# A change to a kernel

A Trainium2 kernel in raw Bass. Each change is traced through the code before it is run; then its result is given, and at the end why.

## The inputs

From the reference program:

~~~python
kernel_name = 'mk_gnn_preln_d4_gnn_r32_c6fd5d'
~~~

The reference program's inputs, by name, type and shape:

~~~text
x: float32 [3125, 64]
src: int32 [103125]
dst: int32 [103125]
edge_attr_64: float32 [103125, 64]
edge_attr_64_n2: float32 [103125, 64]
edge_type_8: int32 [103125]
edge_weight: float32 [103125]
L0_gnn_W_self: float32 [2, 64, 64]
L0_gnn_W_neigh: float32 [2, 64, 64]
L0_gnn_b_neigh: float32 [2, 64]
L1_gnn_a_mu0: float32 [64]
L1_gnn_a_ls0: float32 [64]
L1_gnn_a_mu1: float32 [64]
L1_gnn_a_ls1: float32 [64]
L1_gnn_W0: float32 [64, 64]
L1_gnn_b0: float32 [64]
L1_gnn_W1: float32 [64, 64]
L1_gnn_b1: float32 [64]
L2_gnn_W1l: float32 [64, 320]
L2_gnn_b1l: float32 [320]
L2_gnn_W1r: float32 [64, 320]
L2_gnn_b1r: float32 [320]
L2_gnn_att1: float32 [5, 64]
L2_gnn_bias1: float32 [64]
L2_gnn_W2l: float32 [64, 320]
L2_gnn_b2l: float32 [320]
L2_gnn_W2r: float32 [64, 320]
L2_gnn_b2r: float32 [320]
L2_gnn_att2: float32 [5, 64]
L2_gnn_bias2: float32 [64]
L2_gnn_Wfc: float32 [64, 64]
L2_gnn_bfc: float32 [64]
L3_gnn_W1: float32 [8, 64, 64]
L3_gnn_Q1: float32 [8, 64, 4]
L3_gnn_K1: float32 [8, 64, 4]
L3_gnn_b1: float32 [64]
L3_gnn_W2: float32 [8, 64, 64]
L3_gnn_Q2: float32 [8, 64, 4]
L3_gnn_K2: float32 [8, 64, 4]
L3_gnn_b2: float32 [64]
~~~

## The kernel

This version passes the check below. Parts that the changes do not touch are left out, as marked.

~~~python
import concourse.bass as bass
from concourse import mybir
from concourse.alu_op_type import AluOpType as ALU
from contextlib import ExitStack
F32 = mybir.dt.float32
BF16 = mybir.dt.bfloat16
I32 = mybir.dt.int32
ACT = mybir.ActivationFunctionType
AX = mybir.AxisListType.X
P = 128
N = 3125
E = 103125
D = 64
BN = 125
NB = N // BN
C = 128
NCH = 832
NT = 7
NS = NT * P
EP = 125
HALF = 8
K = 4
U = K * HALF
TURNS = NCH // U
GROUPS = NCH // HALF
PAIR = 2 * HALF
# ... lines 27 to 31 left out
BANK = 512
R = 8
HA = 5
HR = 4
# ... lines 36 to 38 left out
SLOPE = 0.2
# ... lines 40 to 42 left out
def build(nc, io, out):
    ctx = ExitStack()
    with ctx:
        phase = [0]
        def sb(name, shape, dt=F32, stack=ctx, side=None):
            return stack.enter_context(nc.sbuf_tensor(f"{name}_{phase[0]}", shape, dt, side=side))
        def pb(name, shape, dt=F32, stack=ctx):
            return stack.enter_context(nc.psum_tensor(f"{name}_{phase[0]}", shape, dt))
        def sem(name):
            return ctx.enter_context(nc.semaphore(name))
# ... lines 53 to 64 left out
        X = sb("X", [BN, NB, D])
        H = sb("H", [BN, NB, D])
        ident = sb("ident", [P, P])
# ... lines 68 to 73 left out
        att_bc = sb("att_bc", [P, 2, HA * D])
# ... lines 75 to 94 left out
        def link(ins):
            steps[0] += 1
            ins.then_inc(dve_step, 1)
            nc.vector.wait_ge(dve_step, steps[0])
# ... lines 99 to 118 left out
        with st:
# ... lines 120 to 158 left out
            over = sb("over", [P, NT, C], F32, st)
# ... lines 160 to 163 left out
            with nc.Block() as block:
# ... lines 165 to 217 left out
                def _(pool):
# ... lines 219 to 229 left out
                    for t in range(NT):
                        for h in range(2):
                            pool.indirect_dma_start(
                                got[:, t, h, :, :].rearrange("p a k -> p (a k)"), None,
                                meta.rearrange("r a k -> r (a k)"),
                                bass.IndirectOffsetOnAxis(ridx[:, h, t:t + 1], 0)).then_inc(s_got, 16)
# ... lines 236 to 358 left out
        class Counted:
            def __init__(self, name, credit=0):
                self.sem, self.base, self.credit = sem(name), 0, credit
            def at(self, n):
                return self.base + self.credit + n
            def over(self, n):
                self.base += self.credit + n
        NW = 5
# ... lines 367 to 373 left out
        def norm(act, dve, part_of, st_tiles, scale=None):
# ... lines 375 to 381 left out
            link(v.tensor_reduce(mean[:, :], X[:, :, :], AX, ALU.add))
            link(v.tensor_scalar(mean[:, :], mean[:, :], 1.0 / D, None, ALU.mult))
            link(v.tensor_tensor(cen[:, :, :], X[:, :, :], mean[:, :].unsqueeze(2).to_broadcast([BN, NB, D]), ALU.subtract))
            link(v.tensor_tensor(sq[:, :, :], cen[:, :, :], cen[:, :, :], ALU.mult))
            link(v.tensor_reduce(var[:, :], sq[:, :, :], AX, ALU.add))
# ... lines 387 to 391 left out
            for g in range(NB // NW):
                some = slice(NW * g, NW * (g + 1))
                v.scalar_tensor_tensor(H[:, some, :], cen[:, some, :], 0.0, var[:, some].unsqueeze(2).to_broadcast([BN, NW, D]),
# ... lines 395 to 446 left out
        gathered = [Counted(f"gathered_{k}") for k in range(K)]
        stashed = [Counted(f"stashed_{k}", 16) for k in range(K)]
        loaded = [Counted(f"loaded_{k}") for k in range(K)]
        onehots_in = [Counted(f"onehots_loaded_{k}") for k in range(K)]
        narrow_copied = Counted("narrow_onehots_copied")
        attr_loaded = [Counted(f"attr_loaded_{k}") for k in range(K)]
        msg_made = Counted("messages_made", 2)
        onehot_made = Counted("onehots_made")
        chunk_done = Counted("chunks_done", U)
        narrow_made = Counted("narrow_onehots_made")
# ... lines 457 to 463 stand in the diff
        pool_seen = sem("pool_saw_rows_free")
        sp_seen = sem("sp_saw_stash")
        pe_seen = sem("pe_saw_fetched_rows")
        act_seen = sem("scalar_saw_rows")
        def blocks_of(chunk, n, row=None, most=NB - 1):
            return nc.values_load_multi_w_load_instructions(
                (rows[0:1, 0, :] if row is None else row)[:, bass.ds(chunk, n)], engines=[mybir.EngineType.PE], min_val=0, max_val=most,
                skip_runtime_bounds_check_because="blocks are counted below NB")[1]
        def group_of(k):
            return slice(HALF * k, HALF * (k + 1))
        def chunks_free(engine, i, k):
            engine.wait_ge(chunk_done.sem, chunk_done.at((i - 1) * U + HALF * (k + 1)))
        def rows_free(pool, i, k):
            chunks_free(pool, i, k)
            pool.sem_inc(pool_seen, 1)
            pool.wait_ge(stashed[k].sem, stashed[k].at(16 * i))
        def keep_index(act, IDX, index, i, k):
            nc.scalar.activation(IDX[:, k, :], index[:, bass.ds(i * U + HALF * k, HALF)], ACT.Copy).then_inc(index_kept.sem, 1)
        def gather_loop(pool, G, width, table, IDX, free, count=HALF):
            with pool.Fori(0, TURNS) as i:
                for k in range(K):
                    free(pool, i, k)
                    pool.sem_inc(pool_seen, 1)
                    pool.wait_ge(index_kept.sem, index_kept.at(K * i + k + 1))
                    pool.sem_inc(pool_seen, 1)
                    for q in range(count):
                        pool.indirect_dma_start(G[:, HALF * k + q, 0:width], None, table,
                                                bass.IndirectOffsetOnAxis(IDX[:, k, q:q + 1], 0)
                                                ).then_inc(gathered[k].sem, 16)
        def make_onehots(S, i, k, pos):
            return nc.vector.tensor_tensor(
                S[:, group_of(k), :], pos[:, 0:BN].unsqueeze(1).to_broadcast([P, HALF, BN]),
                dloc[:, bass.ds(i * U + HALF * k, HALF)].unsqueeze(2).to_broadcast([P, HALF, BN]), ALU.is_equal)
        def load_onehots(sp, S, i, k):
            sp.dma_start(S[:, group_of(k), :].rearrange("p c d -> p (c d)"),
                         onehots_dram[bass.ds(K * i + k, 1), :, :].rearrange("o p r -> (o p) r")).then_inc(onehots_in[k].sem, 16)
        def zero_sums(ps, zero, banks):
            for k in range(banks):
                nc.tensor.matmul(ps[:, k * BANK:(k + 1) * BANK], zero[:, 0:P], zero[:, :], start=True, stop=True)
        def sum_chunk(ps_sum, S, j, M, width, at):
            return nc.tensor.matmul(ps_sum[0:BN, bass.ds(at, width)], S[:, j, :], M,
                                    start=False, stop=True, skip_group_check=True)
# ... lines 506 to 516 left out
        def dense(cat, k, pieces, take, before=None, after=None, sp_program=None, between=None, act_between=None, also=None, slices=None):
            phase[0] += 1
            es = ExitStack()
            with es:
                catT = sb("catT", [P, 2, P], F32, es)
                ps_t = pb("ps_t", [P, 2, BANK], F32, es)
                ps_o = pb("ps_o", [P, 2, 2, BANK], F32, es)
                with nc.Block() as block:
                    @block.vector
                    def _(dve):
# ... lines 527 to 532 left out
                        dve.sem_inc(dense_ready.sem, 1)
                        for b in range(NB):
                            if slices is not None and b % NW == 0 and b + NW < NB:
                                slices(dve, b // NW + 1)
                                dve.sem_inc(dense_ready.sem, 1)
# ... lines 538 to 541 left out
                        if after is not None:
                            dve.wait_ge(taken_b.sem, taken_b.at(NB))
                            after(dve)
                            dve.sem_inc(after_done.sem, 1)
                    @block.tensor
                    def _(pe):
                        pe.wait_ge(dense_ready.sem, dense_ready.at(1))
                        def turn(b):
# ... lines 550 to 553 left out
                            nc.tensor.transpose(ps_t[0:k, b % 2, 0:BN], cat[:, b, :], ident[0:BN, 0:BN]).then_inc(turned_b.sem, 1)
# ... lines 555 to 609 left out
        def load_low_row(sp, LR, i, k, fetch=FETCH):
# ... lines 611 to 625 left out
        def make_low_onehots(dve, LR, OT, HI, ids, i, k, fetch=FETCH, fifths=None):
# ... lines 627 to 629 left out
            v.tensor_tensor(OT[0:BN, k, :, :, :], LR[0:BN, k, :].rearrange("p (g e) -> p g e", e=P).unsqueeze(2).to_broadcast([BN, fetch, FIVE, P]),
                            ids[0:BN, 0:FIVE].unsqueeze(1).unsqueeze(3).to_broadcast([BN, fetch, FIVE, P]), ALU.is_equal).then_inc(low_made.sem, 1)
# ... lines 632 to 634 left out
        def pick_rows(dve, HI, BR, ps_G, G, i, k, fetch=FETCH, rows_of=None):
# ... lines 636 to 644 left out
            for g in range(fetch):
                dve.wait_ge(row_picked.sem, row_picked.at(fetch * n + g - 1))
                dve.wait_ge(bank_made.sem, bank_made.at(fetch * n + g + 1))
                v.tensor_tensor(BR[:, (fetch * k + g) % 2, :, :], ps_G[:, (fetch * k + g) % 2, 0:D * FIVE].rearrange("p (f b) -> p f b", b=FIVE),
                                HI[:, k, g, :].unsqueeze(1).to_broadcast([P, D, FIVE]), ALU.mult).then_inc(bank_picked.sem, 1)
                dve.wait_ge(bank_picked.sem, bank_picked.at(fetch * n + g + 1))
                v.tensor_reduce(dest[:, g, :], BR[:, (fetch * k + g) % 2, :, :], AX, ALU.add).then_inc(row_picked.sem, 1)
# ... lines 652 to 659 left out
        def weighted_sums(CAT, inv_deg, has, hist):
            phase[0] += 1
            es = ExitStack()
            with es:
                IDX = sb("index", [P, K, HALF], I32, es)
                W = sb("weights", [P, K, HALF], F32, es)
                G = sb("gathered_rows", [P, U, D], F32, es)
# ... lines 667 to 689 left out
                with nc.Block() as block:
                    @block.sync
                    def _(sp):
# ... lines 693 to 699 left out
                        for k in range(K):
                            sp.wait_ge(stashed[k].sem, stashed[k].at(16 * TURNS))
# ... lines 702 to 705 left out
                    def _(act):
                        for k in range(K):
                            keep_index(act, IDX, src_all, 0, k)
                        with act.Fori(0, TURNS) as i:
                            for k in range(K):
                                n = K * i + k
                                if hist:
                                    act.wait_ge(onehot_made.sem, onehot_made.at(n + 1))
                                    act.dma_start(onehots_dram[bass.ds(n, 1), :, :].rearrange("o p r -> (o p) r"),
                                                  S[:, group_of(k), :].rearrange("p c d -> p (c d)")).then_inc(stashed[k].sem, 16)
                                else:
# ... lines 717 to 719 left out
                                    act.wait_ge(stashed[k].sem, stashed[k].at(16 * i))
                                    nc.scalar.activation(ST[0:BN, group_of(k), :], ps_T[0:BN, :, :], ACT.Copy).then_inc(turned_copied.sem, 1)
                                    act.wait_ge(turned_copied.sem, turned_copied.at(n + 1))
                                    act.dma_start(turned_dram[bass.ds(n, 1), :, :].rearrange("o p r -> (o p) r"),
                                                  ST[0:BN, group_of(k), :].rearrange("p c s -> p (c s)")).then_inc(stashed[k].sem, 16)
# ... lines 725 to 779 left out
                    def _(pe):
# ... lines 781 to 789 left out
                        def turn(i, last_turn):
                            for k in range(K):
# ... lines 792 to 802 left out
                                if hist:
                                    pe.wait_ge(onehot_made.sem, onehot_made.at(n + 1))
                                    for j in range(HALF * k, HALF * (k + 1)):
                                        nc.tensor.matmul(ps_hist[0:BN, 0:NB], Lo[:, j, :], Hi[:, j, :], start=False, stop=True,
                                                         skip_group_check=True)
# ... lines 808 to 816 left out
                        if hist:
                            nc.tensor.matmul(ps_hist[:, 0:1], zero[:, 0:P], zero[:, 0:1], start=False, stop=True,
                                             skip_group_check=True).then_inc(finished, 1)
                        else:
                            nc.tensor.matmul(ps_sum[:, 3 * BANK + 3 * P:4 * BANK], zero[:, 0:P], zero[:, 0:P], start=False, stop=True,
                                             skip_group_check=True).then_inc(finished, 1)
# ... lines 823 to 831 left out
        def attribute_sums(AGG, attr, mu, spread, norm_in):
            phase[0] += 1
            es = ExitStack()
            with es:
                IDX = sb("index", [P, K, HALF], I32, es)
                G = sb("gathered_rows", [P, U, D], F32, es)
# ... lines 838 to 853 left out
                with nc.Block() as block:
# ... lines 855 to 914 left out
                    def _(pe):
# ... lines 916 to 936 left out
                        nc.tensor.matmul(ps_sum[:, 3 * BANK + 3 * P:4 * BANK], zero[:, 0:P], zero[:, 0:P], start=False, stop=True,
                                         skip_group_check=True).then_inc(finished, 1)
# ... lines 939 to 1008 left out
        def segments_phase():
            phase[0] += 1
            es = ExitStack()
            with es:
# ... lines 1013 to 1023 left out
                with nc.Block() as block:
                    @block.vector
                    def _(dve):
                        v = nc.vector
                        link(v.tensor_copy(ends[:, 0, :, :], key[:, :, 0].unsqueeze(2).to_broadcast([P, NT, HA])))
                        v.tensor_copy(ends[:, 1, :, :], key[:, :, C - 1].unsqueeze(2).to_broadcast([P, NT, HA])).then_inc(ends_made, 1)
# ... lines 1030 to 1048 left out
                        dve.sem_inc(links_made, 1)
# ... lines 1050 to 1052 left out
                        dve.sem_inc(masks_made, 1)
# ... lines 1054 to 1095 left out
        def softmax_phase(SCORE, heads, leaky, with_self, masks):
            phase[0] += 1
            es = ExitStack()
            with es:
# ... lines 1100 to 1115 left out
                with nc.Block() as block:
# ... lines 1117 to 1149 left out
                    def _(act):
# ... lines 1151 to 1161 left out
                        for n, (place, _, _) in enumerate(leaving):
                            act.wait_ge(sm_turned_out.sem, sm_turned_out.at(n + 1))
                            nc.scalar.activation(SCORE[:, :, place], ps_t[:, n % 2, 0:NS], ACT.Copy).then_inc(sm_copied_out.sem, 1)
                    @block.vector
                    def _(dve):
# ... lines 1167 to 1177 left out
                        def carries(to_right, mask, link_mask, op0, op1, start):
                            n = done[0] = done[0] + 1
                            dve.sem_inc(sm_ends_made.sem, 1)
# ... lines 1181 to 1190 left out
                            dve.sem_inc(sm_carry_made.sem, 1)
# ... lines 1192 to 1207 left out
                        for h in range(heads):
                            dve.wait_ge(sm_copied_in.sem, sm_copied_in.at(h + 1))
                            if leaky:
                                link(v.scalar_tensor_tensor(A[:, h, :], A[:, h, :], SLOPE, A[:, h, :], ALU.mult, ALU.max))
# ... lines 1212 to 1251 left out
                sm_exp_asked.over(2 if with_self else heads)
                if with_self:
                    sm_exp_made.over(2)
                for c in (sm_ends_made, sm_ends_turned, sm_carry_made, sm_carry_turned):
                    c.over(len(rounds))
        mult_made = Counted("products_made")
        act_multiplied = Counted("products_of_scalar")
        last_added = Counted("last_heads_added")
# ... lines 1260 to 1272 stand in the diff
        def stash_group(queue, G, width, stash, i, k):
            queue.wait_ge(gathered[k].sem, gathered[k].at(16 * HALF * (i + 1)))
            queue.sem_inc(sp_seen if width > 2 * D else act_seen, 1)
            queue.dma_start(stash[bass.ds(K * i + k, 1), :, :].rearrange("o p r -> (o p) r"),
                            G[:, group_of(k), 0:width].rearrange("p c f -> p (c f)")).then_inc(stashed[k].sem, 16)
        def pair_scores(SCORE, XR, l, masks):
            phase[0] += 1
            FA = HA * D
            GW = FA + HA
            PW = FA + 2 * HA
            QD = 4
            QT = U // QD
            PT = U // 2
            ZB = 4
            es = ExitStack()
            with es:
                IDX = sb("index", [P, K, HALF], I32, es)
                G = sb("gathered_rows", [P, U, GW], F32, es)
# ... lines 1291 to 1300 stand in the diff
                        def turn(i, last_turn):
                            for k in range(K):
                                stash_group(sp, G, GW, stash_a, i, k)
# ... lines 1304 to 1310 stand in the diff
                            load_turned(sp, ST, 0, k)
                        load_masks(sp, masks)
                        with sp.Fori(0, TURNS - 1) as i:
                            turn(i, False)
                        turn(TURNS - 1, True)
                        for k in range(K):
                            sp.wait_ge(stashed[k].sem, stashed[k].at(16 * TURNS))
# ... lines 1318 to 1330 stand in the diff
                                n = PT * i + m
# ... lines 1332 to 1344 stand in the diff
                            keep_index(act, IDX, src_all, 0, k)
                        def widen(i, m):
                            i, m = i + m // PT, m % PT
                            j = 2 * m
                            if m % 4 == 0:
                                act.wait_ge(loaded[m // 4].sem, loaded[m // 4].at(16 * i + 16))
# ... lines 1351 to 1358 stand in the diff
                                if m % 4 == 3:
                                    act.wait_ge(gathered[m // 4].sem, gathered[m // 4].at(16 * HALF * (i + 1)))
                                    keep_index(act, IDX, src_all, i + 1, m // 4)
                        for m in range(4):
                            widen(0, m)
                        with act.Fori(0, TURNS - 1) as i:
                            turn(i, False)
                        turn(TURNS - 1, True)
# ... lines 1367 to 1406 stand in the diff
                for c in (*loaded, *stashed):
# ... lines 1408 to 1418 stand in the diff
            ONE = 1
            LAST_J = HALF - ONE
            es = ExitStack()
            with es:
                IDX = sb("index", [P, K, HALF], I32, es)
                G = sb("gathered_rows", [P, U, FR], F32, es)
                ST = sb("onehots_turned", [P, U, P], BF16, es)
                T1 = sb("onehots_type", [P, K, HALF, 3 * R], F32, es)
                PQ = sb("picked", [P, K, HALF, 3 * R, HR], F32, es)
                thrice = sb("types_thrice", [P, 3 * R], F32, es)
                RED = sb("query_scores", [P, K, HALF, HR], F32, es)
# ... lines 1430 to 1440 left out
                ps_Q = pb("ps_Q", [P, 2, BANK], F32, es)
                ps_G = pb("ps_G", [P, 2, BANK], F32, es)
                ps_W = pb("ps_W", [P, 2 * BANK], F32, es)
                ps_X = pb("ps_X", [P, BANK], F32, es)
                ids = pb("ps_ids", [P, BANK], F32, es)
                by_type = w3[:, l, :, :].rearrange("i r f -> i f r")
                keys_by_type = wkq[:, l, 0, :, :].rearrange("i r h -> i h r")
                with nc.Block() as block:
                    @block.sync
                    def _(sp):
                        def turn(i, last_turn):
                            for k in range(K):
                                chunks_free(sp, i, k)
                                load_turned(sp, ST, i, k)
                                if not last_turn:
# ... lines 1456 to 1462 left out
                        for c in stashed:
                            sp.wait_ge(c.sem, c.at(16 * TURNS))
                    @block.gpsimd
                    def _(pool):
                        gather_loop(pool, G, FR, rel_table, IDX, rows_free, LAST_J)
                    @block.tensor
                    def _(pe):
                        def turn_rows(i, k):
# ... lines 1471 to 1473 left out
                            pe.sem_inc(pe_seen, 1)
                            pe.wait_ge(rows_kept.sem, rows_kept.at(n))
                            pe.sem_inc(pe_seen, 1)
                            nc.tensor.transpose(ps_X[0:D, 0:P], XF[:, k % 2, :], ident[:, :]).then_inc(rows_turned.sem, 1)
# ... lines 1478 to 1484 left out
                        def turn(i, last_turn):
                            for k in range(K):
                                n = K * i + k
                                if k % 2 == 0:
                                    at = blocks_of(i * U + HALF * k, PAIR)
                                pe.wait_ge(loaded[k].sem, loaded[k].at(16 * i + 16))
                                pe.wait_ge(mult_made.sem, mult_made.at(n))
                                for q in range(HALF):
                                    j = HALF * k + q
                                    last = nc.tensor.matmul(ps_Q[:, q // QH, q % QH * QW:(q % QH + 1) * QW], ST[0:BN, j, :],
                                                            XQ[:, bass.ds(at[j % PAIR] * QW, QW)], start=True, stop=True)
                                last.then_inc(dest_made.sem, 1)
                                if not (last_turn and k + 1 >= K):
# ... lines 1498 to 1502 left out
                        for c in (chunk_done, *stashed, bank_picked, row_picked, low_made, rows_kept, typed_picked):
                            nc.tensor.nop().then_inc(c.sem, c.credit)
# ... lines 1505 to 1515 left out
                    def _(act):
                        def keep_turned(i, k):
                            i, k = i + k // K, k % K
                            n = K * i + k
                            act.wait_ge(rows_turned.sem, rows_turned.at(n + 1))
                            act.wait_ge(typed_made.sem, typed_made.at(n - 1))
                            nc.scalar.activation(XT[:, k % 2, :], ps_X[0:D, 0:P], ACT.Copy).then_inc(rows_kept.sem, 1)
                        def turn(i, last_turn):
                            for k in range(K):
                                if not (last_turn and k + 2 >= K):
                                    keep_turned(i, k + 2)
                                act.wait_ge(row_typed.sem, row_typed.at(K * i + k + 1))
                                act.wait_ge(gathered[k].sem, gathered[k].at(16 * LAST_J * (i + 1)))
                                act.sem_inc(act_seen, 1)
                                act.dma_start(stash_r[bass.ds(K * i + k, 1), :, :].rearrange("o p r -> (o p) r"),
                                              G[:, group_of(k), :].rearrange("p c f -> p (c f)")).then_inc(stashed[k].sem, 16)
                                keep_index(act, IDX, src_type, i + 1, k)
                        for c in (typed_made,):
                            act.sem_inc(c.sem, c.credit)
# ... lines 1535 to 1542 left out
                    def _(dve):
                        v = nc.vector
                        def types_at(i, k):
                            i, k = i + k // K, k % K
                            v.tensor_tensor(T1[:, k, :, :], thrice[:, :].unsqueeze(1).to_broadcast([P, HALF, 3 * R]),
                                            types[:, bass.ds(i * U + HALF * k, HALF)].unsqueeze(2).to_broadcast([P, HALF, 3 * R]), ALU.is_equal).then_inc(leaky_made.sem, 1)
                        def pick_type(i, k):
# ... lines 1550 to 1553 left out
                            dve.wait_ge(row_typed.sem, row_typed.at(n))
                            v.tensor_tensor(WB[:, :, :], ps_W[:, 0:FR * R].rearrange("p (f r) -> p f r", r=R),
                                            T1[:, k, LAST_J, 0:R].unsqueeze(1).to_broadcast([P, FR, R]), ALU.mult).then_inc(typed_picked.sem, 1)
                            chunks_free(dve, i, k)
                            dve.wait_ge(stashed[k].sem, stashed[k].at(16 * i))
                            dve.wait_ge(typed_picked.sem, typed_picked.at(n + 1))
                            v.tensor_reduce(G[:, HALF * k + LAST_J, :], WB[:, :, :], AX, ALU.add).then_inc(row_typed.sem, 1)
                        def pick_row(i, k):
                            i, k = i + k // K, k % K
                            dve.wait_ge(rows_turned.sem, rows_turned.at(K * i + k - 1))
                            pick_rows(dve, HI, BR, ps_G, None, i, k, ONE, XF)
                        def turn(i, last_turn):
                            for k in range(K):
                                n = K * i + k
                                dve.wait_ge(leaky_made.sem, leaky_made.at(n + 1))
                                dve.wait_ge(dest_made.sem, dest_made.at(n + 1))
                                v.tensor_tensor(PQ[:, k, :, :, :].rearrange("p (b c) x h -> p b (c x) h", b=2),
                                                ps_Q[:, :, 0:QH * QW].rearrange("p b (x h) -> p b x h", h=HR),
                                                T1[:, k, :, :].rearrange("p (b c) x -> p b (c x)", b=2).unsqueeze(3).to_broadcast([P, 2, QH * 3 * R, HR]),
                                                ALU.mult).then_inc(mult_made.sem, 1)
                                dve.wait_ge(mult_made.sem, mult_made.at(n + 1))
                                v.tensor_reduce(RED[:, k, :, :], PQ[:, k, :, :, :].rearrange("p c x h -> p c h x"), AX, ALU.add).then_inc(reduced.sem, 1)
                                if not (last_turn and k + 1 >= K):
                                    types_at(i, k + 1)
                                    pick_type(i, k + 1)
                                if not last_turn:
                                    make_low_onehots(dve, LR, OT, HI, ids, i, k + 4, ONE, fifths)
                                if not (last_turn and k + 3 >= K):
                                    pick_row(i, k + 3)
                                dve.wait_ge(gathered[k].sem, gathered[k].at(16 * LAST_J * (i + 1)))
                                dve.wait_ge(reduced.sem, reduced.at(n + 1))
# ... lines 1585 to 1591 stand in the diff
                        make_ids(ids)
                        split_table(HP, rest[:, :, :, :])
                        for k in range(K):
                            make_low_onehots(dve, LR, OT, HI, ids, 0, k, ONE, fifths)
                        for k in range(3):
                            pick_row(0, k)
                        types_at(0, 0)
                        pick_type(0, 0)
# ... lines 1600 to 1602 left out
                for c in (*loaded, *stashed):
                    c.over(16 * TURNS)
                for c in gathered:
                    c.over(16 * LAST_J * TURNS)
                chunk_done.over(NCH)
                index_kept.over(GROUPS + K)
                for c in (dest_made, leaky_made, mult_made, reduced, rows_turned, rows_kept, typed_made, typed_picked, row_typed):
                    c.over(GROUPS)
                picks_over(ONE)
        def shared_sums(SUM, SCORE, heads, width, stash, with_self, last_load=None):
            phase[0] += 1
            out_w = D + heads
            HT = 4
# ... lines 1616 to 1618 left out
            with es:
                G = sb("kept_rows", [P, HT * HALF, width], F32, es)
# ... lines 1621 to 1626 left out
                zero = sb("zero_bank", [P, BANK], F32, es)
                ps_sum = pb("ps_sum", [P, 7 * BANK], F32, es)
                ready, finished = (once(x) for x in ("set_up", "loop_over"))
                with nc.Block() as block:
                    @block.sync
                    def _(sp):
                        def load_rows(i, h):
                            sp.dma_start(G[:, HALF * h:HALF * (h + 1), :].rearrange("p c f -> p (c f)"),
                                         stash[bass.ds(HT * i + h, 1), :, :].rearrange("o p r -> (o p) r")).then_inc(arrived[h].sem, 16)
                        def turn(i):
                            for h in range(HT):
                                if with_self:
                                    sp.wait_ge(mult_made.sem, mult_made.at(HT * i + h + 1))
                                    sp.sem_inc(sp_seen, 1)
# ... lines 1641 to 1643 left out
                                sp.sem_inc(sp_seen, 1)
                                load_rows(i + 1, h)
                                if with_self:
                                    sp.wait_ge(chunk_done.sem, chunk_done.at(HALF * (HT * i + h + 1)))
                                    sp.sem_inc(sp_seen, 1)
# ... lines 1649 to 1658 left out
                    def _(dve):
                        v = nc.vector
                        v.memset(zero[:, :], 0.0).then_inc(ready, 1)
                        with dve.Fori(0, LT) as i:
                            for h in range(HT):
                                n = HT * i + h + 1
                                half = slice(HALF * h, HALF * (h + 1))
                                share = SCORE[:, bass.ds(HALF * (HT * i + h), HALF), :]
# ... lines 1667 to 1670 left out
                                if with_self:
                                    dve.wait_ge(msg_made.sem, msg_made.at(n - 2))
                                    v.tensor_tensor(PR[:, h % 2, :, 0:DH, :], G[:, half, 0:DH * D].rearrange("p c (h f) -> p c h f", f=D),
                                                    share[:, :, 0:DH].unsqueeze(3).to_broadcast([P, HALF, DH, D]), ALU.mult).then_inc(mult_made.sem, 1)
                                    v.tensor_scalar(M[:, half, D:out_w], share[:, :, heads:2 * heads], 1.0, None, ALU.mult).then_inc(own_copied.sem, 1)
                                    dve.wait_ge(act_multiplied.sem, act_multiplied.at(AO * n))
                                    dve.wait_ge(mult_made.sem, mult_made.at(n))
                                    v.tensor_tensor(PR[:, h % 2, :, 3, :], PR[:, h % 2, :, 3, :], PR[:, h % 2, :, 4, :], ALU.add).then_inc(last_added.sem, 1)
                                    dve.wait_ge(mult_made.sem, mult_made.at(n))
# ... lines 1680 to 1683 left out
                                else:
                                    v.tensor_scalar(M[:, half, D:out_w], share, 1.0, None, ALU.mult).then_inc(own_copied.sem, 1)
                                    v.tensor_tensor(M[:, half, 0:D].rearrange("p c (h f) -> p c h f", h=heads),
                                                    G[:, half, 0:D].rearrange("p c (h f) -> p c h f", h=heads),
                                                    share.unsqueeze(3).to_broadcast([P, HALF, heads, D // heads]), ALU.mult).then_inc(msg_made.sem, 1)
                        dve.wait_ge(finished, 1)
                        link(v.tensor_copy(SUM[:, :, :], sums(ps_sum, out_w)))
                    if with_self:
                        @block.scalar
                        def _(act):
                            with act.Fori(0, LT) as i:
                                for h in range(HT):
                                    act.wait_ge(msg_made.sem, msg_made.at(HT * i + h - 1))
                                    nc.scalar.activation(SH[:, h % 2, :, :], SCORE[:, bass.ds(HALF * (HT * i + h), HALF), DH:heads], ACT.Copy).then_inc(shares_kept.sem, 1)
# ... lines 1698 to 1704 left out
                    def _(pe):
                        for c in (msg_made, chunk_done):
                            nc.tensor.nop().then_inc(c.sem, c.credit)
                        pe.wait_ge(ready, 1)
                        zero_sums(ps_sum, zero, 7)
                        with pe.Fori(0, LT) as i:
                            for h in range(HT):
                                for q in range(HALF):
# ... lines 1713 to 1722 left out
                                    sum_chunk(ps_sum, S, j, M[:, j, :], out_w, at[j % PAIR] * P).then_inc(chunk_done.sem, 1)
                        nc.tensor.matmul(ps_sum[:, 6 * BANK + 3 * P:7 * BANK], zero[:, 0:P], zero[:, 0:P], start=False, stop=True,
                                         skip_group_check=True).then_inc(finished, 1)
# ... lines 1726 to 1742 left out
        for l in range(2):
            FA = HA * D
            GW = FA + HA
            PW = FA + 2 * HA
            ls = ExitStack()
            with ls:
                phase[0] += 1
                SCORE = sb("score", [P, NS, 2 * HA], F32, ls)
                xs = ExitStack()
                with xs:
                    XR = sb("xr", [BN, NB * PW], F32, xs)
# ... lines 1754 to 1756 left out
                    with xt:
# ... lines 1758 to 1776 left out
                        def take_xr(act, b, ps_o):
                            for of in (b - 1, b) if b == NB - 1 else (b - 1,) if b > 0 else ():
                                act.wait_ge(multiplied_b.sem, multiplied_b.at(of + 1))
                                nc.scalar.activation(XRv[:, of, 0:GW], ps_o[0:BN, of % 2, 1, 0:GW], ACT.Copy).then_inc(xr_taken.sem, 1)
# ... lines 1781 to 1823 left out
                def own_rows(dve, g, SUM=SUM, XL=XL, lone=lone, xl_back=xl_back, l=l):
# ... lines 1825 to 1829 left out
                    some = slice(NW * g, NW * (g + 1))
# ... lines 1831 to 1854 left out
        for l in range(2):
            FR = D + HR
            ls = ExitStack()
            with ls:
                phase[0] += 1
                SCORE = sb("score", [P, NS, HR], F32, ls)
                xs = ExitStack()
                with xs:
# ... lines 1863 to 1865 left out
                    with xt:
# ... lines 1867 to 1875 left out
                        def between(dve, b, XQv=XQv, Q3v=Q3v):
# ... lines 1877 to 1879 left out
                            some = slice(b + 1 - NW, b + 1)
# ... lines 1881 to 1943 left out
~~~

## The check

Each version is built for the chip and then run in the instruction-level simulator with its race detector on. The run must end, and the outputs must be finite and agree with the reference within bounds. A version can fail by a data race, a semaphore race, a deadlock, NaN or inf, wrong values, a read of memory that it has not written, or a refusal by the build. The simulator fills memory that was never written with NaN and refuses most reads of bytes that still belong to an earlier tile. The race detector takes semaphore waits and drains, with what follows from them, as order. Queue order serves between TensorE's matmuls and transposes, except in the row-tile case below; on another engine it does not order a compute instruction's write after an earlier compute instruction's read, whatever the distance. It also counts as data races, when nothing orders them, two engines on one PSUM bank and 32-partition quadrant, reads included; two matmuls from different row tiles of one tiling mode into one bank and quadrant; and two Pool instructions in which different Q7 cores both read or both write the same 16 partitions, the cores being counted from each operand's start partition. A wait on an engine's compute instruction covers its earlier compute instructions. Most reads of SBUF or PSUM bytes last written under another tensor's name are refused, padding included.

## Change 1, to the kernel above

~~~diff
--- before.py
+++ after.py
@@ -457,7 +457,8 @@
         turned = Counted("onehots_turned")
         turned_copied = Counted("turned_copied", 1)
         dest_made = Counted("dest_rows_made")
-        z_made = Counted("z_made", 16)
+        pair_made = Counted("pairs_made", 16)
+        pair_weighed = Counted("pairs_weighed", 4)
         self_kept = Counted("self_scores_kept", 4)
         widened = Counted("onehots_widened")
         leaky_made = Counted("leaky_made")
@@ -1260,13 +1261,12 @@
         folded = Counted("heads_folded")
         own_copied = Counted("own_shares_copied")
         shares_kept = Counted("shares_kept")
-        reduced = Counted("scores_reduced")
+        reduced = Counted("scores_reduced", 1)
         rows_turned = Counted("fetched_rows_turned", 1)
         rows_kept = Counted("turned_rows_kept", 1)
         typed_made = Counted("rows_by_type_made", 1)
         typed_picked = Counted("rows_by_type_picked", 1)
         row_typed = Counted("rows_of_type_made", 1)
-        scored = Counted("scores_kept", 4)
         def load_turned(sp, ST, i, k):
             sp.dma_start(ST[0:BN, group_of(k), :].rearrange("p c s -> p (c s)"),
                          turned_dram[bass.ds(K * i + k, 1), :, :].rearrange("o p r -> (o p) r")).then_inc(loaded[k].sem, 16)
@@ -1291,10 +1291,10 @@
                 ST = sb("onehots_turned", [P, U, P], BF16, es)
                 WIDE = U // 2
                 SW = sb("onehots_wide", [P, WIDE, P], F32, es)
-                Z = sb("z", [P, ZB, QD, GW], F32, es)
+                WZ = sb("z_weighed", [P, 2, QD, FA], F32, es)
+                att = sb("att_scaled", [P, FA], F32, es)
                 RED = sb("scores_quad", [P, 2, QD, HA], F32, es)
-                ps_Z = pb("ps_Z", [P, 2, 2, BANK], F32, es)
-                ps_att = pb("ps_att", [P, BANK], F32, es)
+                ps_Z = pb("ps_Z", [P, ZB, 2, BANK], F32, es)
                 with nc.Block() as block:
                     @block.sync
                     def _(sp):
@@ -1304,7 +1304,7 @@
                                 if last_turn and k >= K // 2:
                                     continue
                                 ahead, slot = i + (k + K // 2) // K, (k + K // 2) % K
-                                sp.wait_ge(z_made.sem, z_made.at(4 * (K * i + k - 1)))
+                                sp.wait_ge(pair_made.sem, pair_made.at(4 * (K * i + k - 1)))
                                 sp.sem_inc(sp_seen, 1)
                                 load_turned(sp, ST, ahead, slot)
                         for k in range(K // 2):
@@ -1318,13 +1318,13 @@
                     @block.gpsimd
                     def _(pool):
                         def added_and_stashed(pool, i, k):
-                            pool.wait_ge(z_made.sem, z_made.at(4 * (K * (i - 1) + k + 1)))
+                            pool.wait_ge(pair_made.sem, pair_made.at(4 * (K * (i - 1) + k + 1)))
                             pool.sem_inc(pool_seen, 1)
                             pool.wait_ge(stashed[k].sem, stashed[k].at(16 * i))
                         gather_loop(pool, G, GW, xl_table, IDX, added_and_stashed)
                     @block.tensor
                     def _(pe):
-                        for c in (z_made, self_kept, scored, *stashed):
+                        for c in (pair_made, pair_weighed, self_kept, *stashed):
                             nc.tensor.nop().then_inc(c.sem, c.credit)
                         with pe.Fori(0, TURNS) as i:
                             for m in range(PT):
@@ -1332,13 +1332,18 @@
                                 if m % 8 == 0:
                                     at = blocks_of(i * U + 2 * m, PAIR)
                                 pe.wait_ge(widened.sem, widened.at(n + 1))
-                                pe.wait_ge(z_made.sem, z_made.at(n - 1))
-                                pe.wait_ge(self_kept.sem, self_kept.at(n - 1))
+                                pe.wait_ge(pair_weighed.sem, pair_weighed.at(n + 1 - ZB))
+                                pe.wait_ge(self_kept.sem, self_kept.at(n + 1 - ZB))
                                 for q in range(2):
                                     j = 2 * m + q
-                                    last = nc.tensor.matmul(ps_Z[:, m % 2, q, 0:PW], SW[0:BN, j % WIDE, :],
-                                                            XR[:, bass.ds(at[j % PAIR] * PW, PW)], start=True, stop=True)
-                                last.then_inc(dest_made.sem, 1)
+                                    nc.tensor.matmul(ps_Z[:, m % ZB, q, 0:PW], SW[0:BN, j % WIDE, :],
+                                                     XR[:, bass.ds(at[j % PAIR] * PW, PW)], start=True, stop=False, skip_group_check=True)
+                                if m % 4 == 0:
+                                    pe.wait_ge(gathered[m // 4].sem, gathered[m // 4].at(16 * HALF * (i + 1)))
+                                for q in range(2):
+                                    last = nc.tensor.matmul(ps_Z[:, m % ZB, q, 0:GW], ident[:, :], G[:, 2 * m + q, :],
+                                                            start=False, stop=True, skip_group_check=True)
+                                last.then_inc(pair_made.sem, 1)
                     @block.scalar
                     def _(act):
                         for k in range(K):
@@ -1351,8 +1356,8 @@
                             nc.scalar.activation(SW[0:BN, j % WIDE:j % WIDE + 2, :], ST[0:BN, j:j + 2, :], ACT.Copy).then_inc(widened.sem, 1)
                         def turn(i, last_turn):
                             for m in range(PT):
-                                act.wait_ge(dest_made.sem, dest_made.at(PT * i + m + 1))
-                                nc.scalar.activation(SCORE[:, bass.ds(i * U + 2 * m, 2), HA:2 * HA], ps_Z[:, m % 2, :, GW:PW],
+                                act.wait_ge(pair_made.sem, pair_made.at(PT * i + m + 1))
+                                nc.scalar.activation(SCORE[:, bass.ds(i * U + 2 * m, 2), :], ps_Z[:, m % ZB, :, FA:PW],
                                                      ACT.Copy).then_inc(self_kept.sem, 1)
                                 if not (last_turn and m >= PT - 4):
                                     widen(i, m + 4)
@@ -1367,40 +1372,37 @@
                     @block.vector
                     def _(dve):
                         v = nc.vector
-                        def add(i, p):
+                        def weigh(i, p, e):
                             i, p = i + p // QT, p % QT
                             n = QT * i + p
-                            if p % 2 == 0:
-                                dve.wait_ge(gathered[p // 2].sem, gathered[p // 2].at(16 * HALF * (i + 1)))
-                            dve.wait_ge(scored.sem, scored.at(n + 1 - ZB))
-                            for e in range(2):
-                                j = QD * p + 2 * e
-                                dve.wait_ge(self_kept.sem, self_kept.at(2 * n + e + 1))
-                                v.tensor_tensor(Z[:, p % ZB, 2 * e:2 * e + 2, :], G[:, j:j + 2, :], ps_Z[:, e, :, 0:GW], ALU.add).then_inc(z_made.sem, 1)
-                        def weigh(i, p):
-                            i, p = i + p // QT, p % QT
-                            z = Z[:, p % ZB, :, 0:FA]
-                            dve.wait_ge(z_made.sem, z_made.at(2 * (QT * i + p + 1)))
-                            v.scalar_tensor_tensor(z, z, 0.0, ps_att[:, 0:FA].unsqueeze(1).to_broadcast([P, QD, FA]), ALU.max, ALU.mult).then_inc(mult_made.sem, 1)
+                            dve.wait_ge(reduced.sem, reduced.at(n - 1))
+                            dve.wait_ge(self_kept.sem, self_kept.at(2 * n + e + 1))
+                            v.scalar_tensor_tensor(WZ[:, p % 2, 2 * e:2 * e + 2, :], ps_Z[:, (2 * p + e) % ZB, :, 0:FA], 0.0,
+                                                   att[:, :].unsqueeze(1).to_broadcast([P, 2, FA]), ALU.max, ALU.mult).then_inc(pair_weighed.sem, 1)
                         def reduce(i, p):
-                            dve.wait_ge(mult_made.sem, mult_made.at(QT * i + p + 1))
-                            v.tensor_reduce(RED[:, p % 2, :, :], Z[:, p % ZB, :, 0:FA].rearrange("p c (h f) -> p c h f", f=D), AX, ALU.add).then_inc(reduced.sem, 1)
+                            n = QT * i + p
+                            dve.wait_ge(pair_weighed.sem, pair_weighed.at(2 * n + 2))
+                            v.tensor_reduce(RED[:, p % 2, :, :], WZ[:, p % 2, :, :].rearrange("p c (h f) -> p c h f", f=D), AX, ALU.add).then_inc(reduced.sem, 1)
                         def score(i, p):
-                            dve.wait_ge(reduced.sem, reduced.at(QT * i + p + 1))
-                            v.tensor_tensor(SCORE[:, bass.ds(i * U + QD * p, QD), 0:HA], RED[:, p % 2, :, :], Z[:, p % ZB, :, FA:GW], ALU.add).then_inc(scored.sem, 1)
+                            n = QT * i + p
+                            dve.wait_ge(reduced.sem, reduced.at(n + 1))
+                            dve.wait_ge(self_kept.sem, self_kept.at(2 * n + 2))
+                            some = SCORE[:, bass.ds(i * U + QD * p, QD), 0:HA]
+                            v.tensor_tensor(some, RED[:, p % 2, :, :], some, ALU.add)
                         def turn(i, last_turn):
                             for p in range(QT):
-                                if not (last_turn and p >= QT - 2):
-                                    add(i, p + 2)
+                                more = not (last_turn and p == QT - 1)
+                                if more:
+                                    weigh(i, p + 1, 0)
                                 reduce(i, p)
-                                if not (last_turn and p == QT - 1):
-                                    weigh(i, p + 1)
+                                if more:
+                                    weigh(i, p + 1, 1)
                                 score(i, p)
-                        link(v.tensor_scalar(ps_att[:, 0:FA], att_bc[:, l, :], 1.0 - SLOPE, None, ALU.mult))
+                        dve.sem_inc(reduced.sem, reduced.credit)
+                        link(v.tensor_scalar(att[:, :], att_bc[:, l, :], 1.0 - SLOPE, None, ALU.mult))
                         link(v.memset(SCORE[:, NCH:NS, :], 0.0))
-                        add(0, 0)
-                        add(0, 1)
-                        weigh(0, 0)
+                        for e in range(2):
+                            weigh(0, 0, e)
                         with dve.Fori(0, TURNS - 1) as i:
                             turn(i, False)
                         turn(TURNS - 1, True)
@@ -1408,11 +1410,10 @@
                     c.over(16 * TURNS)
                 for c in gathered:
                     c.over(16 * HALF * TURNS)
-                for c in (dest_made, z_made, self_kept, widened):
+                for c in (pair_made, pair_weighed, self_kept, widened):
                     c.over(NCH // 2)
                 index_kept.over(GROUPS + K)
-                for c in (mult_made, reduced, scored):
-                    c.over(NCH // QD)
+                reduced.over(NCH // QD)
         def relation_scores(SCORE, XQ, src_type, types, fifths, l, masks):
             phase[0] += 1
             FR = D + HR
@@ -1585,7 +1586,7 @@
                                 dve.wait_ge(row_typed.sem, row_typed.at(n + 1))
                                 v.tensor_tensor(SCORE[:, bass.ds(i * U + HALF * k, HALF), :], RED[:, k, :, :],
                                                 G[:, group_of(k), D:FR], ALU.add).then_inc(chunk_done.sem, HALF)
-                        for c in (rows_turned, row_typed):
+                        for c in (rows_turned, row_typed, reduced):
                             dve.sem_inc(c.sem, c.credit)
                         link(v.memset(SCORE[:, NCH:NS, :], 0.0))
                         link(v.tensor_copy(thrice[:, :].rearrange("p (s r) -> p s r", r=R), pos[:, 0:R].unsqueeze(1).to_broadcast([P, 3, R])))
~~~

### Trace

1. Hunks in order:
   - Counters: `z_made` becomes `pair_made` (credit 16), `pair_weighed` (credit 4) is new, `reduced` gains credit 1, `scored` goes.
   - Tensors: `Z` is replaced by `WZ` and `att` in SBUF; `ps_Z` grows to `[P, ZB, 2, BANK]`; `ps_att` goes.
   - Sync and Pool: their waits move from `z_made` to `pair_made`.
   - Tensor: adds `G` by an identity matmul and waits on `pair_weighed`, `self_kept` and `gathered`.
   - Scalar: copies columns `FA:PW` (10 columns) into all of `SCORE`'s last axis.
   - Vector: `add` goes; `weigh`, `reduce` and `score` are rewritten.
   - Closing `over` calls change; the relation phase gains a credit for `reduced`.

2. Space. `Z` was 4·4·325·4 = 20800 B per partition. `WZ` is 2·4·320·4 = 10240 B and `att` 1280 B, so SBUF shrinks. `ps_Z` is 4·2 = 8 banks, all of PSUM. Could some outer tensor hold a bank? `relation_scores` already takes 2+2+2+1+1 = 8 banks inside the same `build`, so nothing at the outermost level holds one. The dense phases' PSUM is on their own `es`. PSUM opened by an unseen line within this layer would be needed to break it; none is printed.

3. Matmul arithmetic. The first matmul writes `0:PW` = 330 columns with `start=True`, from `SW[0:BN, ...]` (K=125, M=128). The second uses `ident[:, :]` (K=128, M=128) onto `0:GW` = 325 columns with `start=False`. The Trainium skill's PSUM page says that a first matmul clears the bank's bits and sets those it writes, and that a later one without the flag adds where the bit is set. Columns 0–324 therefore hold xr+xl, and 325–329 hold xr alone, the self scores. The two values of `q` are two separate banks, so one start does not clear the other's bits. Every operand is F32, and both matmuls start at partition 0. The group is left `stop=False` on columns 325–329: is that harmful? The same page measures last_mm as without effect on the hardware, and both calls carry `skip_group_check=True`. How the simulator treats an unstopped column is not printed; this is a small residual doubt.

4. Could NaN in one row of `G` spread through the identity? The gather fills `G[:, HALF * k + q, 0:width]` on all 128 partitions with width GW, and the matmul reads exactly those columns. `PE` waits `gathered[m // 4].at(16 * HALF * (i + 1))` at m = 0, 4, 8, 12, eight DMAs of 16 each, covering chunks 8k..8k+7. The bytes are written.

5. PSUM slots. Pair n uses slot n%4, and PT = 16 keeps the phase across turns. n=0 waits both counters at(-3) = base+1, met by the credits. n=4 waits at(1): pair 0 weighed and copied. n=415 waits at(412), meaning pair 411. The Scalar read waits `pair_made.at(PT * i + m + 1)`; the Vector read waits `self_kept.at(2 * n + e + 1)`, so Scalar has left those two banks before Vector enters; `PE` returns after both. No two engines meet in a bank. `(2 * p + e) % ZB` gives the same slot as m.

6. Freeing `G`. Pool waits `pair_made.at(4 * (K * (i - 1) + k + 1))`. At i=1, k=0 that is at(4): pairs 0–3 complete, which are all the identity reads of group 0. At i=0, k=3 it is at(0), met by the credit of 16. The stash read is covered by `stashed`.

7. `ST` and `SW`. Sync for group g waits at(4(g-1)), pairs of groups up to g-2, and reloads the slot of group g-2, whose widening preceded those pairs. Scalar widens pair m+4 after `pair_made` for m; `SW` has 8 pair slots, so it overwrites pair m-4, already multiplied. Those reads are ordered.

8. Vector, first trips. The credit makes `reduced` base+1. `weigh(0,0,e)` waits at(-1) = base. Turn p=0: `weigh(0,1,0)` waits at(0), met by the credit; `reduce(0)` waits `pair_weighed.at(2)`; `weigh(0,1,1)`; `score(0)` waits `reduced.at(1)`. `weigh` of quad 2 waits at(1), so `WZ` slot 0 has been read by `reduce(0)`. Middle: quad 8 from p=7 becomes i+1, p=0, n=8(i+1), slot 0, waiting at(n-1), which includes `reduce` of n-2. Last: p=7 of the final turn skips both weighs.

9. `score` no longer increments anything. Does `reduce(n+2)` overwrite `RED[p % 2]` while `score(n)` reads it? It waits `pair_weighed.at(2 * n + 2)` for its own quad, met by `weigh(n+2, 1)`, which is issued after `score(n)`. By the check's rule, a wait on an engine's compute instruction covers its earlier compute instructions. Ordered.

10. `score` in place: `SCORE[..., 0:HA]` was written by Scalar for both pairs, and `self_kept.at(2 * n + 2)` covers them. Output and input are the same elements. `memset(SCORE[:, NCH:NS, :])` touches chunks 832–895 only. `weigh` has one PSUM input and an SBUF `att`, written under `link` first. The final `score` is followed by the block's end, as the old unwaited `scored` increment was.

11. Semaphore totals. `pair_made`, `pair_weighed` and `self_kept` rise 416 = NCH//2; `reduced` rises 208 = NCH//QD plus its credit. `dest_made` and `mult_made` are no longer raised here and are dropped from `over`. In the relation phase `reduced` gets its credit in the list and `over(GROUPS)`. `pair_weighed`'s credit comes from `PE` before its matmuls, and Vector increments only after `self_kept`, hence after it.

12. Deadlock? Pair 2n+3 needs pair 2n-1 weighed, which Vector does without any later pair. The index for turn i+1 is kept after `gathered` of turn i, and Pool needs that index, completed pairs and completed stashes. `PE`'s wait for group g needs stashes of group g-4, which Sync issues earlier. No cycle appears.

13. The riskiest new access is the `RED` reuse after the unincremented `score`, closed by `dve.wait_ge(pair_weighed.sem, pair_weighed.at(2 * n + 2))`; after it comes the full PSUM, which the relation phase's eight banks support. The forecast is a pass.

Verdict before the run: it passes the check (chance of passing: 83 in 100).

### Result

The version passed the check.

## Why change 1 passed

A near version failed with a data race:

~~~text
PsumBankConflict: PSUM bank conflict (core 0): Activation READ(ps_Z_15) and the earlier DVE READ(ps_Z_15) both use PSUM bank 0, partitions 0-31, and nothing orders them: the earlier instruction is DVE instruction #3963 and engine Activation is only synchronized with DVE instructions through #3960.
[cut]
~~~

From that version to this one:

~~~diff
--- before.py
+++ after.py
@@ -1377,5 +1377,5 @@
                             n = QT * i + p
                             dve.wait_ge(reduced.sem, reduced.at(n - 1))
-                            dve.wait_ge(pair_made.sem, pair_made.at(2 * n + e + 1))
+                            dve.wait_ge(self_kept.sem, self_kept.at(2 * n + e + 1))
                             v.scalar_tensor_tensor(WZ[:, p % 2, 2 * e:2 * e + 2, :], ps_Z[:, (2 * p + e) % ZB, :, 0:FA], 0.0,
                                                    att[:, :].unsqueeze(1).to_broadcast([P, 2, FA]), ALU.max, ALU.mult).then_inc(pair_weighed.sem, 1)
~~~

The easiest place to break was the PSUM bank that two engines both read. After `pair_made` reaches n+1, Scalar copies columns `FA:PW` of `ps_Z[:, m % ZB, :, FA:PW]`, and Vector's `weigh` reads columns `0:FA` of the same two banks. The columns are disjoint, but the check counts two engines on one bank and 32-partition quadrant, reads included; the Trainium skill's PSUM page says the same of ScalarE and VectorE reads.

The line that keeps it right is `dve.wait_ge(self_kept.sem, self_kept.at(2 * n + e + 1))`. `self_kept` is raised by the Scalar copy itself, so Vector enters the banks of pair 2n+e only after Scalar has finished there. `PE` returns to a slot only after both `pair_weighed.at(n + 1 - ZB)` and `self_kept.at(n + 1 - ZB)`.

The near version waited on `pair_made` in that one line. Scalar and Vector were then released by the same matmul, with nothing between them. Its message names exactly this: an Activation read and an earlier DVE read of `ps_Z_15`, bank 0, partitions 0-31, unordered.

On a chip. No chip run of this version is shown, and a pass in the simulator leaves that open.

The trace in hindsight. Step 5 decided it: "Scalar has left those two banks before Vector enters". Step 13 ranked the `RED` reuse as riskiest, though the near run points to this PSUM wait; `RED` is closed as step 9 says.

In step 7, g is the index K·i+k of the stash step, not the group loaded: at k=2, i=0 Sync waits at(4), and `slot` is 0, `ahead` 1, so the slot of group 0 receives group 4, which is "the slot of group g-2" as the step says.

The pass settles step 3's doubt about `stop=False` for the simulator, and step 2's about unseen PSUM tensors, which rested on left-out lines.

To carry over. When a change makes Scalar and Vector read different columns of the same PSUM bank and quadrant, check that something orders one read after the other, such as a wait on the other's own increment, and not only each one's wait on the matmul that filled the bank.
